# A change to a kernel

A Trainium2 kernel in raw Bass for eight cores. Each change is traced through the code before it is run; then its result is given, and at the end why.

## The inputs

From the reference program:

~~~python
kernel_name = 'mk_adj_preln_d4_adj_r2_ff6ac5'
~~~

The reference program's inputs, by name, type and shape, before any split over the cores:

~~~text
x: float32 [8, 1024, 128]
adj: int32 [1024, 1024]
L0_gnn_Wq: float32 [128, 128]
L0_gnn_bq: float32 [128]
L0_gnn_Wk: float32 [128, 128]
L0_gnn_bk: float32 [128]
L0_gnn_Wv: float32 [128, 128]
L0_gnn_bv: float32 [128]
L0_gnn_Wo: float32 [128, 128]
L0_gnn_bo: float32 [128]
L0_gnn_gamma: float32 [128]
L0_gnn_beta: float32 [128]
L1_gnn_W: float32 [128, 128]
L1_gnn_a: float32 [256, 1]
L2_gnn_W: float32 [128, 128]
L2_gnn_a: float32 [256, 1]
L3_gnn_mlp1_w: float32 [128, 256]
L3_gnn_mlp1_b: float32 [256]
L3_gnn_mlp2_w: float32 [256, 128]
L3_gnn_mlp2_b: float32 [128]
L3_gnn_W_fc: float32 [256, 256]
L3_gnn_a_fc: float32 [512, 1]
L3_gnn_W_hand: float32 [128, 128]
L3_gnn_a_hand: float32 [256, 1]
~~~

## The kernel

This version passes the check below. Parts that the changes do not touch are left out, as marked.

~~~python
import math
from contextlib import ExitStack
import concourse.bass as bass
from concourse import mybir
F32 = mybir.dt.float32
F32R = mybir.dt.float32r
BF16 = mybir.dt.bfloat16
I32 = mybir.dt.int32
ALU = mybir.AluOpType
ACT = mybir.ActivationFunctionType
AX_X = mybir.AxisListType.X
P = 128
N = 1024
F = 128
NT = N // P
PAIRS = NT // 2
PW = 2 * P
HEADS = 4
D = F // HEADS
HALF = 512
HALF_TILES = HALF // P
QC = 4
PIECES = ((0, HALF, 8, 0), (HALF, PW, 4, 8), (HALF + PW, PW, 4, 12))
UNITS = 16
GROUPS = ((0, 4), (4, 4), (8, 4), (12, 2), (14, 2))
LAST = 2
ADJ_RING = 4
# ... lines 28 to 44 left out
LOWEST_WEIGHT = math.exp(-2.0 * CLIP)
SCORE_SCALE = 1.0 / math.sqrt(D)
S1, MINUS_S1, STEEP_S1 = F, F + 1, F + 2
FE = F + 3
def layout(widths):
    at, out = 0, {}
    for name, w in widths:
        out[name] = slice(at, at + w)
        at += w
    return out, at
FIRST, FIRST_W = layout([("wq", F), ("wk", F), ("wv", F), ("bv", F), ("bq", 1), ("bk", 1)])
LATER, LATER_W = layout(
# ... lines 57 to 68 left out
class Norm:
# ... lines 70 to 105 left out
    def vector_scale(self, dve, t):
        dve.wait_ge(self.rstd_made, t + 1)
        dve.tensor_scalar(self.y[:, t, :], self.x[:, t, :], self.mv[:, t, 0:1], self.rstd[:, t:t + 1],
                          ALU.subtract, ALU.mult).then_inc(self.y_made, 1)
    def vector_minus_mr(self, dve, t0, t1):
        dve.wait_ge(self.rstd_made, t1)
        dve.scalar_tensor_tensor(out=self.minus_mr[:, t0:t1], in0=self.mv[:, t0:t1, 0], scalar=-1.0,
                                 in1=self.rstd[:, t0:t1], op0=ALU.mult, op1=ALU.mult).then_inc(self.minus_mr_made, t1 - t0)
    def scalar_relu_scale(self, act, t):
        act.wait_ge(self.minus_mr_made, t + 1)
        act.activation(self.y[:, t, :], self.x[:, t, :], ACT.Relu, bias=self.minus_mr[:, t:t + 1],
# ... lines 117 to 122 left out
class Gat:
    def __init__(self, c, tag, k, kind, x, x_in, x_out, norm, ps, w, nbias, shared, hT=None, hT_made=None):
        self.k, self.kind, self.x, self.x_in, self.x_out, self.norm = k, kind, x, x_in, x_out, norm
# ... lines 126 to 143 left out
        self.t_made = c.sem(f"{tag}_t_made")
        self.pr_made = c.sem(f"{tag}_pr_made")
        self.turn_done = c.sem(f"{tag}_turn_done")
        self.prT_made = c.sem(f"{tag}_prT_made")
        self.weighed = c.sem(f"{tag}_weighed")
        self.rden_made = c.sem(f"{tag}_rden_made")
        if kind != "hand":
# ... lines 151 to 155 left out
        if kind == "hand":
            self.cut_made = c.sem(f"{tag}_cut_made")
            self.exp2_made = c.sem(f"{tag}_exp2_made")
# ... lines 159 to 172 left out
    def tensor_s2(self, pe, p):
        pe.wait_ge(self.hT_made, p + 1)
        if self.shares(p):
            pe.wait_ge(self.H_made, p - self.preps + 1)
        pe.matmul(self.prep(p)[0][:, 0:PW], self.w["s2_wide"][:, self.k, :], self.hT[:, p * PW:(p + 1) * PW], start=True,
                  stop=True).then_inc(self.s2_done, 1)
    def tensor_H(self, pe, p):
        if self.shares(p):
            pe.wait_ge(self.H_made, p - self.preps + 1)
        if self.kind == "hand" and p < self.own:
            pe.wait_ge(self.s2_made, p + 1)
        for q in range(2):
            t = 2 * p + q
            last = pe.matmul(self.prep(p)[1][:, q * FE:(q + 1) * FE], self.hT[:, t * P:(t + 1) * P],
                             self.w["later"][:, LATER[f"W{self.k}"]], start=True, stop=True)
        last.then_inc(self.H_done, 1)
# ... lines 189 to 191 left out
    def scalar_s2(self, act, p):
        act.wait_ge(self.s2_done, p + 1)
        act.activation(self.s2row[:, p * PW:(p + 1) * PW], self.prep(p)[0][:, 0:PW], ACT.Copy).then_inc(self.s2_made, 1)
    def scalar_H(self, act, p):
        act.wait_ge(self.H_done, p + 1)
        act.activation(self.H[:, 2 * p:2 * p + 2, :], self.prep(p)[1][:, 0:2 * FE].rearrange("p (t f) -> p t f", t=2),
                       ACT.Copy).then_inc(self.H_made, 1)
# ... lines 199 to 201 left out
    def vector_max(self, dve, t):
        if t == 0:
            dve.wait_ge(self.s2_made, PAIRS)
            dve.wait_ge(self.w["nbias_made"], NT)
        if t >= 2:
            dve.wait_ge(self.t_made, t - 1)
        dve.tensor_tensor_reduce(self.m["y"][:, t % 2, :], self.s2row[:], self.nbias[:, t, :], 0.25, LOWEST,
                                 ALU.subtract, ALU.max, self.u[:, t:t + 1]).then_inc(self.y_max, 1)
    def vector_shift(self, dve, t):
        dve.wait_ge(self.y_max, t + 1)
        dve.wait_ge(self.H_made, t // 2 + 1)
        one = slice(t, t + 1)
        dve.scalar_tensor_tensor(out=self.below[:, one], in0=self.u[:, one], scalar=-4.0 * SLOPE,
                                 in1=self.H[:, t, STEEP_S1:STEEP_S1 + 1], op0=ALU.mult,
                                 op1=ALU.add).then_inc(self.below_made, 1)
    def vector_scores(self, dve, t):
        one = slice(t, t + 1)
        if t >= 2:
            dve.wait_ge(self.pr_made, t - 1)
        dve.scalar_tensor_tensor(out=self.m["t"][:, t % 2, :], in0=self.s2row[:],
                                 scalar=self.H[:, t, MINUS_S1:MINUS_S1 + 1], in1=self.m["y"][:, t % 2, :],
                                 op0=ALU.max, op1=ALU.add).then_inc(self.t_made, 1)
        dve.wait_ge(self.below_made, t + 1)
        dve.scalar_tensor_tensor(out=self.shift[:, one], in0=self.u[:, one], scalar=-4.0, in1=self.below[:, one],
                                 op0=ALU.mult, op1=ALU.min).then_inc(self.shift_made, 1)
    def vector_rden(self, dve, t):
        dve.wait_ge(self.pr_made, t + 1)
        dve.reciprocal(self.rden[:, t:t + 1], self.den[:, t:t + 1]).then_inc(self.rden_made, 1)
    def vector_finish(self, dve, t):
        m = self.m
        if self.kind == "plain":
            dve.wait_ge(self.weighed, t + 1)
            dve.wait_ge(self.rden_made, t + 1)
            dve.scalar_tensor_tensor(out=self.x[:, t, :], in0=self.acc(t), scalar=self.rden[:, t:t + 1],
                                     in1=self.x[:, t, :], op0=ALU.mult, op1=ALU.add).then_inc(self.x_out, 1)
        elif self.kind == "elu":
            dve.wait_ge(self.out_made, t + 1)
            dve.scalar_tensor_tensor(out=m["part"][:, t, :], in0=m["ev"][:, t, :], scalar=1.0, in1=m["rv"][:, t, :],
                                     op0=ALU.min, op1=ALU.add).then_inc(self.rest_made, 1)
            dve.wait_ge(self.rest_made, t + 1)
            dve.scalar_tensor_tensor(out=self.x[:, t, :], in0=m["part"][:, t, :], scalar=-1.0, in1=self.x[:, t, :],
                                     op0=ALU.add, op1=ALU.add).then_inc(self.x_out, 1)
        else:
            dve.wait_ge(self.exp2_made, t + 1)
            dve.wait_ge(self.rest_made, t + 1)
            dve.tensor_tensor(m["part"][:, t, :], m["part"][:, t, :], m["ev"][:, t, :],
                              ALU.add).then_inc(self.sum_made, 1)
            dve.wait_ge(self.sum_made, t + 1)
            dve.scalar_tensor_tensor(out=self.x[:, t, :], in0=m["part"][:, t, :], scalar=0.0, in1=self.x[:, t, :],
                                     op0=ALU.max, op1=ALU.add).then_inc(self.x_out, 1)
# ... lines 252 to 257 stand in the diff
                self.vector_max(dve, t)
                self.vector_shift(dve, t)
# ... lines 260 to 272 stand in the diff
        act.wait_ge(self.shift_made, t + 1)
        if t >= 3:
            act.wait_ge(self.turn_done, t - 2)
        act.activation(m["pr"][:, t % 3, :], m["t"][:, t % 2, :], ACT.Exp, bias=self.shift[:, t:t + 1], scale=STEEP,
                       accum_out=self.den[:, t:t + 1]).then_inc(self.pr_made, 1)
    def scalar_evacuate(self, act, t):
        act.wait_ge(self.turn_done, t + 1)
        if t >= 2:
            act.wait_ge(self.weighed, t - 1)
        act.activation(self.m["prT"][:, t % 2, :], self.turned(t), ACT.Copy).then_inc(self.prT_made, 1)
    def scalar_outs(self, act, t):
        if self.kind == "plain":
            return
        act.wait_ge(self.weighed, t + 1)
        act.wait_ge(self.rden_made, t + 1)
        one = self.rden[:, t:t + 1]
# ... lines 289 to 298 stand in the diff
                self.scalar_exp(act, t)
            if 0 <= t - 1 < NT:
                self.scalar_evacuate(act, t - 1)
            if t < NT:
                early(t)
            if 0 <= t - 2 < NT:
# ... lines 305 to 312 stand in the diff
        if t == 0:
            pe.wait_ge(self.H_made, PAIRS)
        if t >= 2:
            pe.wait_ge(self.prT_made, t - 1)
        for j in range(NT):
            last = pe.transpose(self.turned(t)[:, j * P:(j + 1) * P], self.m["pr"][:, t % 3, j * P:(j + 1) * P],
                                self.w["ident"])
        last.then_inc(self.turn_done, 1)
    def tensor_warm(self, pe):
        pe.wait_ge(self.H_made, PAIRS)
        for made, count in ((self.y_max, 1), (self.t_made, 1)):
# ... lines 324 to 330 left out
    def tensor_weigh(self, pe, t):
        pe.wait_ge(self.prT_made, t + 1)
        if t >= 2:
            pe.wait_ge(self.x_out if self.kind == "plain" else self.out_made, t - 1)
        for j in range(NT):
            last = pe.matmul(self.acc(t), self.m["prT"][:, t % 2, j * P:(j + 1) * P], self.H[:, j, 0:F],
                             start=(j == 0), stop=(j == NT - 1))
        last.then_inc(self.weighed, 1)
    def tensor(self, pe, early, late):
        self.tensor_warm(pe)
        for t in range(NT + 7):
# ... lines 342 to 348 left out
            late(t)
# ... lines 350 to 354 left out
class Fc:
    def __init__(self, c, tag, x_in, norm, ps, w, big, shared):
# ... lines 357 to 362 left out
        self.F_row = self.f1row
# ... lines 364 to 366 left out
        self.E = c.sb(f"{tag}_E", [P, NT])
        self.D = c.sb(f"{tag}_D", [P, NT])
        self.prT = big
        self.rden = c.sb(f"{tag}_rden", [P, NT])
        self.v, self.ev, self.g, self.g2T = shared
# ... lines 372 to 386 left out
        self.F_cut = c.sem(f"{tag}_F_cut")
        self.prT_made = c.sem(f"{tag}_prT_made")
# ... lines 389 to 392 left out
        self.cut_made = c.sem(f"{tag}_cut_made")
        self.exp2_made = c.sem(f"{tag}_exp2_made")
# ... lines 395 to 418 left out
    def scalar_o1(self, act, p):
        act.wait_ge(self.o1_done, p + 1)
        b1 = self.w["later"][:, LATER["b1"]]
        for c in range(2):
            act.activation(self.o1T[:, c, p * PW:(p + 1) * PW], self.o1_ps(p)[:, c, :], ACT.Relu,
                           bias=b1[:, c:c + 1]).then_inc(self.o1_made, 1)
    def tensor_H(self, pe, t):
        pe.wait_ge(self.o1_made, 2 * (t // 2) + 2)
        if 1 <= t < 4:
            pe.wait_ge(self.H_made, t)
        wfc = self.w["later"][:, LATER["wfc"]].rearrange("p (c n) -> p c n", c=2)
        for c in range(2):
            last = pe.matmul(self.H_ps(t), self.o1T[:, c, t * P:(t + 1) * P], wfc[:, c, :], start=(c == 0), stop=(c == 1))
        last.then_inc(self.H_done, 1)
    def scalar_H(self, act, t):
        act.wait_ge(self.H_done, t + 1)
        act.activation(self.H[:, t, 0:W2 + 1], self.H_ps(t), ACT.Copy).then_inc(self.H_made, 1)
# ... lines 436 to 443 left out
        act.activation(self.f1row[:, p * PW:(p + 1) * PW], self.f1_ps(p), ACT.Copy).then_inc(self.f1_made, 1)
    def vector_factors(self, dve):
        dve.wait_ge(self.H_made, NT)
        dve.tensor_reduce(self.f2max[:], self.H[:, :, 0], AX_X, ALU.max).then_inc(self.f2max_made, 1)
        dve.wait_ge(self.G_made, 1)
        dve.tensor_scalar(self.mG[:, 0:1], self.G[:], -STEEP, None, ALU.mult).then_inc(self.mG_made, 1)
        dve.tensor_scalar(self.mG[:, 1:2], self.G[:], -SLOPE, None, ALU.mult).then_inc(self.mG_made, 1)
        for k in range(2):
            half = slice(k * HALF, (k + 1) * HALF)
# ... lines 453 to 464 stand in the diff
    def scalar_factors(self, act):
        act.wait_ge(self.mG_made, 2)
        act.wait_ge(self.f1_made, PAIRS)
        act.activation(self.E[:], self.H[:, :, 0], ACT.Exp, bias=self.mG[:, 0:1], scale=STEEP).then_inc(self.ED_made, 1)
        act.activation(self.D[:], self.H[:, :, 0], ACT.Exp, bias=self.mG[:, 1:2], scale=SLOPE).then_inc(self.ED_made, 1)
        for k in range(2):
            half = slice(k * HALF, (k + 1) * HALF)
            act.activation(self.F_row[:, half], self.f1row[:, half], ACT.Exp, bias=self.mG[:, 0:1],
                           scale=-STEEP).then_inc(self.F_made, 1)
    def vector_v(self, dve, t):
        acc = self.acc(t)
        dve.wait_ge(self.acc_done, t + 1)
        dve.reciprocal(self.rden[:, t:t + 1], acc[:, W2:W2 + 1]).then_inc(self.rden_made, 1)
        dve.wait_ge(self.rden_made, t + 1)
        if t >= 3:
            dve.wait_ge(self.g_made, t - 2)
        dve.tensor_scalar(self.v[:, t % 3, :], acc[:, 0:W2], self.rden[:, t:t + 1], None,
                          ALU.mult).then_inc(self.v_made, 1)
    def vector_cut(self, dve, t):
        dve.wait_ge(self.exp1_made, t + 1)
        ev = self.ev[:, t % 3, :]
        dve.tensor_scalar(ev, ev, 1.0, None, ALU.min).then_inc(self.cut_made, 1)
    def vector_g(self, dve, t):
        dve.wait_ge(self.exp2_made, t + 1)
        if t >= 3:
            dve.wait_ge(self.gT_done, t - 2)
        dve.scalar_tensor_tensor(out=self.g[:, t % 3, :], in0=self.v[:, t % 3, :], scalar=0.0,
                                 in1=self.ev[:, t % 3, :], op0=ALU.max, op1=ALU.add).then_inc(self.g_made, 1)
    def vector_g2T(self, dve, t):
        dve.wait_ge(self.gT_done, t + 1)
        dve.scalar_tensor_tensor(out=self.g2T[:, :, t * P:(t + 1) * P], in0=self.gT_ps(t), scalar=-1.0,
                                 in1=self.o1T[:, :, t * P:(t + 1) * P], op0=ALU.add,
# ... lines 497 to 511 stand in the diff
            act.wait_ge(self.g_made, t - 2)
        act.activation(self.ev[:, t % 3, :], self.v[:, t % 3, :], ACT.Exp).then_inc(self.exp1_made, 1)
    def scalar_exp2(self, act, t):
        act.wait_ge(self.cut_made, t + 1)
        ev = self.ev[:, t % 3, :]
        act.activation(ev, ev, ACT.Exp, bias=self.w["minus1"][:]).then_inc(self.exp2_made, 1)
    def scalar_o2T(self, act, p):
        act.wait_ge(self.m2_done, p + 1)
        act.activation(self.o2T[:, p * PW:(p + 1) * PW], self.m2_ps(p), ACT.Relu,
                       bias=self.w["later"][:, LATER["b2"]]).then_inc(self.o2T_made, 1)
    def scalar_o2(self, act, p):
        act.wait_ge(self.nat_done, p + 1)
        act.activation(self.o2m1[:, 2 * p:2 * p + 2, :], self.m2_ps(p).rearrange("p (t f) -> p t f", t=2), ACT.Identity,
# ... lines 525 to 543 stand in the diff
        for j in range(NT):
            if t % HALF_TILES == 0:
                pe.wait_ge(self.prT_made, t // HALF_TILES * NT + j + 1)
            last = pe.matmul(self.acc(t), self.prT[:, j, t * P:(t + 1) * P], self.H[:, j, 1:W2 + 2], start=(j == 0),
                             stop=(j == NT - 1))
        last.then_inc(self.acc_done, 1)
    def tensor_gT(self, pe, t):
        pe.wait_ge(self.g_made, t + 1)
        if t >= 2:
            pe.wait_ge(self.g2T_made, t - 1)
        for c in range(2):
            last = pe.transpose(self.gT_ps(t)[:, c, :], self.g[:, t % 3, c * P:(c + 1) * P], self.w["ident"])
        last.then_inc(self.gT_done, 1)
    def tensor_mlp2(self, pe, p):
        pe.wait_ge(self.g2T_made, 2 * p + 2)
        if 1 <= p < PAIRS - 1:
            pe.wait_ge(self.o2_made, p)
        w2 = self.w["later"][:, LATER["w2"]].rearrange("p (c n) -> p c n", c=2)
        for c in range(2):
            last = pe.matmul(self.m2_ps(p), w2[:, c, :], self.g2T[:, c, p * PW:(p + 1) * PW], start=(c == 0), stop=(c == 1))
        last.then_inc(self.m2_done, 1)
    def tensor_nat(self, pe, p):
        pe.wait_ge(self.o2T_made, p + 1)
        for q in range(2):
            t = 2 * p + q
            last = pe.transpose(self.m2_ps(p)[:, q * P:(q + 1) * P], self.o2T[:, t * P:(t + 1) * P], self.w["ident"])
# ... lines 570 to 588 stand in the diff
        self.front = [("k", 1, 0), ("v", 1, 0)]
        self.at = [[] for _ in range(UNITS + 1)]
        self.late = [[] for _ in range(UNITS + 1)]
        self.at[0] += [("q", 1, 0)]
        self.at[2] += [("setup", 0, 0)]
        for g in range(3):
            u = QC * (g + 1) + 1
            self.at[u] += [("sumsT", g, 0)]
            if g == 0:
                self.at[u + 1] += [("rows", g, 0)]
                self.late[u + 1] += [("R", g, 0), ("R", g, 1)]
                self.at[u + 2] += [("R", g, 2), ("R", g, 3)]
                continue
            self.late[u] += [("rows", g, 0)]
# ... lines 603 to 605 left out
        self.late[13] += [("O", 0, 0)]
        self.late[15] += [("sumsT", 3, 0), ("R", 2, 2)]
        self.late[16] += [("rows", 3, 0), ("sumsT", 4, 0), ("R", 2, 3), ("R", 3, 0), ("rows", 4, 0), ("R", 3, 1),
                          ("R", 4, 0), ("R", 4, 1), ("O", 1, 0)]
        order = self.pre + self.front + [j for u in range(UNITS + 1) for j in self.at[u] + self.late[u]]
# ... lines 611 to 629 left out
class Attention:
    def __init__(self, c, tmp, tag, x, x_out, norm, y, ps, w, clip_high, adj, first, nbias):
        sb = lambda name, shape, dt=F32: c.sb(f"{tag}_{name}", shape, dt, tmp)
        self.x, self.x_out, self.norm, self.y = x, x_out, norm, y
        self.psum = ps
# ... lines 635 to 637 left out
        self.high_wide = flat[:, 0:NT * HALF].rearrange("p (c n) -> p c n", n=HALF)
        self.high_narrow = flat[:, NT * HALF:NT * N].rearrange("p (q c n) -> p q c n", q=2, n=PW)
        self.jobs = Jobs()
        self.hot = sb("hot", [P, QC - 1 + D])
# ... lines 642 to 646 left out
        self.wt = sb("wt", [P, WT_RING, HEADS, HALF])
        self.ctxu = sb("ctxu", [P, 2, QC, HALF])
        self.sums_sb = sb("sums_sb", [P, HALF])
        self.rec = sb("rec", [P, HALF_TILES, HEADS, QC])
        self.recT = sb("recT", [P, 2, HALF_TILES, P])
        self.recR = sb("recR", [P, 2, HALF], F32R)
        self.select = sb("select", [P, QC, P], F32R)
        self.total = sb("total", [P, 2, HALF])
        self.part = sb("part", [P, PARTS, HALF])
# ... lines 656 to 684 left out
    def tensor_job(self, pe, job):
        kind, k, h = job
        i, dst = self.jobs.index[job], self.res(job)
        w, first = self.w, self.first
        cols = slice(k * HALF, (k + 1) * HALF)
# ... lines 690 to 693 left out
        if kind == "turn":
            pe.wait_ge(self.norm.y_made, HALF_TILES * (k + 1))
            for t in range(HALF_TILES):
                last = pe.transpose(dst[:, t * P:(t + 1) * P], self.y[:, HALF_TILES * k + t, :], w["ident"])
        elif kind in "qk":
            self.wait_used(pe, ("turn", k, 0))
            last = pe.matmul(dst, first[:, FIRST["w" + kind]], self.hT[:, cols], start=True, stop=True)
        elif kind == "v":
            self.wait_used(pe, ("turn", k, 0))
            for t in range(HALF_TILES):
                n = (HALF_TILES * k + t) * P
                last = pe.matmul(dst[:, t * P:(t + 1) * P], self.hT[:, n:n + P], first[:, FIRST["wv"]], start=True,
                                 stop=True)
        elif kind == "setup":
# ... lines 708 to 719 left out
        elif kind == "sumsT":
            pe.wait_ge(self.sums_out, k + 1)
            for t in range(HALF_TILES):
                last = pe.transpose(dst[:, t * P:(t + 1) * P], self.sums_sb[:, t * P:(t + 1) * P], w["ident"])
        elif kind == "R":
            self.wait_used(pe, ("rows", k, 0))
            last = pe.matmul(dst, self.select[:, h, :], self.recR[:, k % 2, :], start=True, stop=True)
        elif kind == "rows":
            pe.wait_ge(self.rec_split, 2 * k + 2)
            for t in range(HALF_TILES):
                last = pe.transpose(dst[:, t * P:(t + 1) * P], self.recT[:, k % 2, t, :], w["ident"])
        else:
            pe.wait_ge(self.added, ADDS[k])
            start, width, _, _ = PIECES[k]
            for t in range(width // P):
                for s in range(HALF // width):
                    at = s * width + t * P
                    last = pe.matmul(dst[:, t * P:(t + 1) * P], self.total[:, k, at:at + P], w["later"][:, LATER["wo"]],
                                     start=(s == 0), stop=((s + 1) * width == HALF))
# ... lines 739 to 756 left out
    def chunks(self, u):
        piece = max(p for p, (_, _, _, unit) in enumerate(PIECES) if unit <= u)
        start, width, _, unit = PIECES[piece]
        per = HALF // width
        return start, width, [per * (u - unit) + s for s in range(per)]
    def tensor_scores(self, pe, u):
# ... lines 763 to 768 left out
        elif u == HALF_TILES:
            self.wait_used(pe, ("k", 1, 0))
        elif u == NT:
            self.wait_used(pe, ("q", 1, 0))
        for s, c in enumerate(chunks):
            for h in range(HEADS):
                own = slice(h * D, (h + 1) * D)
                last = pe.matmul(self.scores[:, h, s * width:(s + 1) * width], self.qkT["k"][own, c * P:(c + 1) * P],
                                 self.qkT["q"][own, start:start + width], start=True, stop=True,
                                 tile_position=(h * D, 0))
        last.then_inc(self.qk_done, 1)
    def tensor_context(self, pe, u):
# ... lines 781 to 785 left out
        elif u > 0:
# ... lines 787 to 791 left out
        elif u == HALF_TILES:
            self.wait_used(pe, ("v", 1, 0))
        ctx = self.context_bank(u)
        for s, c in enumerate(chunks):
            cols = slice(s * width, (s + 1) * width)
            for h in range(HEADS):
                pe.matmul(ctx[h * D:(h + 1) * D, cols], self.vn[:, c, h * D:(h + 1) * D],
                          self.wt[:, u % WT_RING, h, cols], start=True, stop=True, tile_position=(0, h * D))
        if i == 0 and g > 0:
            pe.wait_ge(self.sums_out, g)
        for h in range(HEADS):
            last = pe.matmul(self.sums[h * D:(h + 1) * D, :], self.hot[:, QC - 1 - i:QC - 1 - i + D],
                             self.wt[:, u % WT_RING, h, :], start=(i == 0), stop=(i == GROUPS[g][1] - 1),
                             tile_position=(0, h * D))
        last.then_inc(self.pv_done, 1)
    def tensor(self, pe):
        pe.wait_ge(self.w["ident_made"], 1)
        for made, count in ((0, 3 * WARM), (HALF_TILES, WARM)):
# ... lines 810 to 820 left out
        for u in range(UNITS + 1):
# ... lines 822 to 831 left out
            for j in self.jobs.late[u]:
# ... lines 833 to 835 left out
    def scalar_exp(self, act, u):
        for p in range(2):
            act.wait_ge(self.qk_done, u + 1)
            if u >= WT_RING:
                act.wait_ge(self.pv_done, u - WT_RING + 1)
            act.activation(self.wt[:, u % WT_RING, 2 * p:2 * p + 2, :], self.scores[:, 2 * p:2 * p + 2, :], ACT.Exp,
                           bias=self.w["minus_clip"][:], scale=SCORE_SCALE).then_inc(self.exp_made, 1)
# ... lines 843 to 855 left out
    def scalar_job(self, act, job):
        kind, k, h = job
        if kind in ("turn", "q", "setup", "rows"):
            act.wait_ge(self.work_full, self.jobs.full(job))
        if kind == "turn":
            act.activation(self.hT[:, k * HALF:(k + 1) * HALF], self.res(job),
                           ACT.Relu).then_inc(self.work_used[self.jobs.bank(job)], 1)
        elif kind == "q":
            act.activation(self.qkT["q"][:, k * HALF:(k + 1) * HALF], self.res(job), ACT.Identity,
                           bias=self.first[:, FIRST["bq"]]).then_inc(self.work_used[self.jobs.bank(job)], 1)
        elif kind == "rows":
# ... lines 867 to 870 left out
        elif kind == "setup":
            act.activation(self.setup[:], self.res(job)[:, 0:2 * GATS + 4],
                           ACT.Copy).then_inc(self.work_used[self.jobs.bank(job)], 1)
    def scalar_edge(self, act, c):
        act.wait_ge(self.w["adj_here"][c % ADJ_RING], 16 * (c // ADJ_RING + 1))
        act.activation(self.high_wide[:, c, :], self.adj[:, c % ADJ_RING, 0:HALF], ACT.Identity,
                       bias=self.w["lowest"][:], scale=1.0 - LOWEST_WEIGHT).then_inc(self.wide_made, 1)
    def scalar_nbias(self, act, t):
        act.wait_ge(self.w["adj_here"][t % ADJ_RING], 16 * ((NT + t) // ADJ_RING + 1))
        act.activation(self.nbias[:, t, :], self.adj[:, t % ADJ_RING, :], ACT.Relu, bias=self.w["far"][:],
                       scale=-FAR).then_inc(self.w["nbias_made"], 1)
    def scalar(self, act, next_norm):
        act.wait_ge(self.consts_made, 7)
        act.activation(self.first_exp[:], self.w["minus1"][:], ACT.Exp)
        for j in self.jobs.pre:
            if j == ("q", 0, 0):
                act.wait_ge(self.w["first_here"], 16)
            self.scalar_job(act, j)
        self.scalar_exp(act, 0)
        for u in range(UNITS + 1):
            if u > 1:
                self.scalar_sums(act, u - 2)
                self.scalar_context(act, u - 2)
            if WIDE_BY_ACT <= u + 1 < NT:
                self.scalar_edge(act, u + 1)
            if u + 1 < UNITS:
                self.scalar_exp(act, u + 1)
            if NBIAS_AT <= u < NBIAS_AT + NT - NBIAS_LATE:
                self.scalar_nbias(act, u - NBIAS_AT)
            if u < UNITS:
                for j in self.jobs.at[u] + self.jobs.late[u]:
                    self.scalar_job(act, j)
        self.scalar_sums(act, UNITS - 1)
        self.scalar_job(act, ("rows", 3, 0))
        self.scalar_context(act, UNITS - 1)
        self.scalar_job(act, ("rows", 4, 0))
        for t in range(NT - NBIAS_LATE, NT):
            self.scalar_nbias(act, t)
        for t in range(HALF_TILES):
            next_norm.scalar_relu_scale(act, t)
    def vector_edge(self, dve, c):
        dve.wait_ge(self.w["adj_here"][c % ADJ_RING], 16 * (c // ADJ_RING + 1))
        second = self.adj[:, c % ADJ_RING, HALF:N].rearrange("p (q n) -> p q n", q=2)
        if c < WIDE_BY_ACT:
            dve.tensor_scalar(self.high_wide[:, c, :], self.adj[:, c % ADJ_RING, 0:HALF], 0, LOWEST_WEIGHT, ALU.is_gt,
                              ALU.max).then_inc(self.wide_made, 1)
        dve.tensor_scalar(self.high_narrow[:, :, c, :], second, 0, LOWEST_WEIGHT, ALU.is_gt,
                          ALU.max).then_inc(self.narrow_made, 1)
    def vector_clip(self, dve, u, p):
        start, width, chunks = self.chunks(u)
        dve.wait_ge(self.exp_made, 2 * u + p + 1)
        dve.wait_ge(self.wide_made if width == HALF else self.narrow_made, chunks[-1] + 1)
        wt = self.wt[:, u % WT_RING, 2 * p:2 * p + 2, :]
        if width == HALF:
            high = self.high_wide[:, chunks[0]:chunks[0] + 1, :]
        else:
            high = self.high_narrow[:, (start - HALF) // PW, chunks[0]:chunks[0] + 2, :].rearrange("p (o c) n -> p o (c n)", o=1)
        high = high.broadcast_to([P, 2, HALF])
        dve.scalar_tensor_tensor(out=wt, in0=wt, scalar=LOWEST_WEIGHT, in1=high, op0=ALU.max,
                                 op1=ALU.min).then_inc(self.wt_made, 1)
    def vector_job(self, dve, job):
        kind, k, h = job
        if kind in ("turn", "q", "setup", "rows"):
            return
        res, used = self.res(job), self.work_used[self.jobs.bank(job)]
        tiles = slice(HALF_TILES * k, HALF_TILES * (k + 1))
        if kind == "k":
            dve.wait_ge(self.work_full, self.jobs.full(job))
            dve.tensor_scalar(self.qkT["k"][:, k * HALF:(k + 1) * HALF], res, self.first[:, FIRST["bk"]], None,
# ... lines 940 to 943 left out
        if kind == "v":
            dve.tensor_tensor(self.vn[:, tiles, :], rows,
                              self.first[:, FIRST["bv"]].rearrange("p (o f) -> p o f", o=1).broadcast_to([P, HALF_TILES, F]),
                              ALU.add).then_inc(used, 1)
        elif kind == "sumsT":
            n = GROUPS[k][1]
            dve.reciprocal(self.rec[:, :, :, 0:n],
                           res.rearrange("p (t h i) -> p t h i", t=HALF_TILES, h=HEADS)[:, :, :, 0:n]).then_inc(used, 1)
            self.vector_split(dve, k)
        elif kind == "R":
# ... lines 954 to 964 left out
            dve.tensor_tensor(dst, res, self.ctxu[:, g % 2, i, :], ALU.mult).then_inc(used, 1)
        else:
            start, width, _, _ = PIECES[k]
            tiles = slice(start // P, (start + width) // P)
# ... lines 969 to 994 left out
    def vector_hb(self, dve, k):
        tiles = slice(HALF_TILES * k, HALF_TILES * (k + 1))
        dve.wait_ge(self.norm.y_made, HALF_TILES * (k + 1))
        dve.wait_ge(self.w["later_here"], 16)
        bo = self.w["later"][:, LATER["bo"]].rearrange("p (o f) -> p o f", o=1).broadcast_to([P, HALF_TILES, F])
        dve.scalar_tensor_tensor(out=self.hb[:, tiles, :], in0=self.y[:, tiles, :], scalar=0.0, in1=bo, op0=ALU.max,
                                 op1=ALU.add).then_inc(self.hb_made, 1)
    def vector_centre(self, dve, t):
        dve.wait_ge(self.z_norm.mv_made, t + 1)
        dve.scalar_tensor_tensor(out=self.z[:, t, :], in0=self.z[:, t, :], scalar=self.z_norm.mv[:, t, 0:1],
                                 in1=self.w["later"][:, LATER["gamma"]], op0=ALU.subtract,
                                 op1=ALU.mult).then_inc(self.zg_made, 1)
    def vector_x(self, dve, t):
# ... lines 1008 to 1010 left out
        dve.scalar_tensor_tensor(out=self.x[:, t, :], in0=self.z[:, t, :], scalar=self.z_norm.rstd[:, t:t + 1],
                                 in1=self.xb[:, t, :], op0=ALU.mult, op1=ALU.add).then_inc(self.x_out, 1)
    def vector(self, dve, next_norm):
        self.norm.vector_statistics(dve, 0, HALF_TILES)
        for t in range(HALF_TILES):
            self.norm.vector_scale(dve, t)
        self.norm.vector_statistics(dve, HALF_TILES, NT)
        for t in range(HALF_TILES, NT):
# ... lines 1019 to 1028 left out
        for u in range(UNITS + 1):
# ... lines 1030 to 1039 left out
            if u < UNITS:
                for j in self.jobs.late[u]:
                    self.vector_job(dve, j)
            if u < UNITS - 1:
                for kind, g, i in self.jobs.late[u]:
# ... lines 1045 to 1048 left out
            if u == 13:
                self.z_norm.vector_statistics(dve, 0, HALF_TILES)
                for t in range(HALF_TILES):
                    self.vector_centre(dve, t)
        self.vector_tail(dve, next_norm)
    def vector_tail(self, dve, next_norm):
        z_norm = self.z_norm
        second, third = range(HALF_TILES, HALF_TILES + LAST), range(NT - LAST, NT)
# ... lines 1057 to 1066 left out
        for t in range(HALF_TILES):
            self.vector_x(dve, t)
        next_norm.vector_statistics(dve, 0, HALF_TILES)
        job("O", 1, 0)
        z_norm.vector_statistics(dve, second[0], second[-1] + 1)
        next_norm.vector_minus_mr(dve, 0, HALF_TILES)
        for t in second:
# ... lines 1074 to 1079 left out
        for t in second:
# ... lines 1081 to 1083 left out
        next_norm.vector_statistics(dve, second[0], second[-1] + 1)
# ... lines 1085 to 1087 left out
        for t in range(HALF_TILES, NT):
            next_norm.vector_scale(dve, t)
    def gpsimd(self, pool, next_norm):
# ... lines 1091 to 1096 left out
        pool.memset(w["minus1"][:], -1.0).then_inc(self.consts_made, 1)
# ... lines 1098 to 1102 left out
        for t in (0, HALF_TILES):
            self.norm.gpsimd_rstd(pool, w["minus_half"], t, t + HALF_TILES)
# ... lines 1105 to 1107 left out
        for i in range(QC):
            pool.tensor_tensor(self.select[:, i, :].rearrange("p (h d) -> p h d", h=HEADS),
                               heads[:, :, 0, i:i + 1].broadcast_to([P, HEADS, D]),
                               heads[:, :, 1, i:i + 1].broadcast_to([P, HEADS, D]), ALU.add).then_inc(self.select_made, 1)
# ... lines 1112 to 1116 left out
        second, third = (HALF_TILES, NT - LAST), (NT - LAST, NT)
        for norm, (t0, t1) in ((self.z_norm, (0, HALF_TILES)), (next_norm, (0, HALF_TILES)), (self.z_norm, second),
                               (self.z_norm, third), (next_norm, second), (next_norm, third)):
            norm.gpsimd_rstd(pool, w["minus_half"], t0, t1)
    def gpsimd_setup(self, pool):
        w = self.w
        self.wait_used(pool, ("setup", 0, 0))
        for g in range(GATS):
            wide = w["later"][:, LATER[f"W{g}"]]
            for col, by in ((S1, 1.0), (MINUS_S1, -1.0), (STEEP_S1, STEEP)):
                pool.tensor_scalar(wide[:, col:col + 1], self.setup[:, 2 * g:2 * g + 1], by, 0.0, ALU.mult,
# ... lines 1128 to 1137 left out
def program(nc, x_in, adj_in, adjT_in, first_in, later_in, out):
    with ExitStack() as ctx:
# ... lines 1140 to 1147 left out
        w = {"later": later, "ident_t": ident, "ident": ident[:], "s2_wide": c.sb("s2_wide", [P, GATS, P]),
             "f1_wide": c.sb("f1_wide", [P, 2, P]), "minus1": c.sb("minus1", [P, 1]), "far": bounds[:, 0:1],
# ... lines 1150 to 1159 left out
        psum = ctx.enter_context(nc.psum_tensor("psum", [P, 8, HALF], F32))
        norm0 = Norm(c, "ln0", x, y, x_loaded)
        norm1 = Norm(c, "ln1", x, y, x1, by_act=HALF_TILES)
# ... lines 1163 to 1166 left out
        def gat_ps(*preps, last=None):
            own = PAIRS if last is None else PAIRS - 1
# ... lines 1169 to 1184 left out
        hand = Gat(c, "hand", 2, "hand", x, x3, x4, None, gat_ps((7, 7), last=(1, 2)), w, nbias, shared, fc.o2T, fc.o2T_made)
        for name, n in (("y", 2), ("t", 2), ("pr", 3), ("prT", 2)):
            shared[name] = c.sb(f"gat_{name}", [P, n, N])
        for name in ("ev", "rv", "part"):
            shared[name] = c.sb(f"gat_{name}", [P, NT, F])
        fc.v, fc.ev, fc.g = (c.sb(f"fc_{n}", [P, 3, W2]) for n in ("v", "ev", "g"))
# ... lines 1191 to 1194 left out
        def _(sp):
            def load_adj(dram, t):
                sp.dma_start(adj[:, t % ADJ_RING, :], dram[t * P:(t + 1) * P, :]).then_inc(adj_here[t % ADJ_RING], 16)
            for k in range(2):
                tiles = slice(HALF_TILES * k, HALF_TILES * (k + 1))
                sp.dma_start(x[:, tiles, :], rows(x_in)[:, tiles, :]).then_inc(x_here[k], 16)
            sp.dma_start(first[:], first_in).then_inc(w["first_here"], 16)
            for k in range(2):
                sp.wait_ge(x_here[k], 16)
                sp.sem_inc(x_loaded, HALF_TILES)
# ... lines 1205 to 1219 left out
            for p in range(PAIRS):
                sp.wait_ge(x4, 2 * p + 2)
                sp.dma_start(rows(out)[:, 2 * p:2 * p + 2, :], x[:, 2 * p:2 * p + 2, :]).then_inc(stored, 16)
            sp.wait_ge(stored, 16 * PAIRS)
        @block.gpsimd
        def _(pool):
            att.gpsimd(pool, norm1)
            pool.wait_ge(x1, NT)
            pool.memset(fc.H[:, :, W2 + 1:W2 + 2], 1.0).then_inc(w["ones_made"], 1)
            for t in range(NT):
                norm2.gpsimd_rstd(pool, w["minus_half"], t, t + 1)
# ... lines 1231 to 1236 stand in the diff
        def _(dve):
            def norm_behind(norm):
                def before(i):
                    if 0 <= i - 1 < NT:
                        norm.vector_stats(dve, i - 1)
                    if EAGER <= i - 1 < NT:
                        norm.vector_mean(dve, i - 1)
                        norm.vector_eps(dve, i - 1, i)
                        if i - 1 == EAGER:
                            norm.vector_scale(dve, i - 2)
                        norm.vector_scale(dve, i - 1)
                def after(i):
                    if 0 <= i - 1 < EAGER:
                        norm.vector_mean(dve, i - 1)
                    if 0 <= i - 2 < EAGER - 1:
                        norm.vector_scale(dve, i - 2)
                    if 0 <= i - 1 < EAGER:
                        norm.vector_eps(dve, i - 1, i)
                return before, after
            att.vector(dve, norm1)
# ... lines 1257 to 1263 stand in the diff
        @block.scalar
        def _(act):
            def gat_early(nxt):
                def early(t):
                    if (p := pair_at(t, 7)) is not None:
                        nxt.scalar_products(act, p)
                    if (p := pair_at(t, 6)) is not None:
                        nxt.scalar_hT(act, p)
# ... lines 1272 to 1288 left out
            for p in range(2, PAIRS):
                gat1.scalar_hT(act, p)
            for p in range(2, PAIRS):
                gat1.scalar_s2(act, p)
            for p in range(2, PAIRS):
# ... lines 1294 to 1296 left out
            fc.scalar_hT(act, 1)
            fc.scalar_hT(act, 2)
            fc.scalar_o1(act, 1)
            for p in range(1, PAIRS):
                if p + 2 < PAIRS:
                    fc.scalar_hT(act, p + 2)
                if p + 1 < PAIRS:
                    fc.scalar_o1(act, p + 1)
                for t in (2 * p, 2 * p + 1):
# ... lines 1306 to 1312 stand in the diff
                def early(t):
                    if (p := pair_at(t, 6)) is not None:
                        nxt.tensor_turn(pe, p)
                return early
            def gat_late(nxt):
                def late(t):
                    if (p := pair_at(t, 6)) is not None:
                        nxt.tensor_products(pe, p)
                return late
# ... lines 1322 to 1344 left out
            for p in range(2, PAIRS):
                gat1.tensor_turn(pe, p)
            for p in range(2, PAIRS):
                gat1.tensor_s2(pe, p)
            for p in range(2, PAIRS):
# ... lines 1350 to 1355 left out
            for p in range(1, PAIRS):
                if p + 2 < PAIRS:
                    fc.tensor_turn(pe, p + 2)
                if p + 1 < PAIRS:
# ... lines 1360 to 1363 left out
            fc.tensor(pe, hand)
            hand.tensor(pe, lambda t: None, lambda t: None)
# ... lines 1366 to 1407 left out
~~~

## The check

Each version is built for the chip and then run in the instruction-level simulator with its race detector on. The run must end, and the outputs must be finite and agree with the reference within bounds. A version can fail by a data race, a semaphore race, a deadlock, NaN or inf, wrong values, a read of memory that it has not written, or a refusal by the build. The simulator fills memory that was never written with NaN and refuses most reads of bytes that still belong to an earlier tile.

## Change 1, to the kernel above

~~~diff
--- before.py
+++ after.py
@@ -252,6 +252,20 @@
     def vector_cut(self, dve, t):
         dve.wait_ge(self.out_made, t + 1)
         dve.tensor_scalar(self.m["ev"][:, t, :], self.m["ev"][:, t, :], 1.0, None, ALU.min).then_inc(self.cut_made, 1)
+    def vector_hand(self, dve):
+        for t in range(NT):
+            self.vector_max(dve, t)
+            self.vector_shift(dve, t)
+            self.vector_scores(dve, t)
+            if t >= 1:
+                self.vector_rden(dve, t - 1)
+        for t in range(5):
+            self.vector_cut(dve, t)
+        self.vector_rden(dve, NT - 1)
+        for t in range(NT):
+            if t >= 5:
+                self.vector_cut(dve, t)
+            self.vector_finish(dve, t)
     def vector(self, dve, before, after):
         for t in range(NT + 6):
             if t < NT:
@@ -260,13 +274,10 @@
                 self.vector_scores(dve, t)
             if 1 <= t <= NT:
                 self.vector_rden(dve, t - 1)
-            if self.kind == "hand" and 0 <= t - 3 < NT:
-                self.vector_cut(dve, t - 3)
-            lag = 4 if self.kind == "hand" else 3
-            before(t - lag)
-            if 0 <= t - lag < NT:
-                self.vector_finish(dve, t - lag)
-            after(t - lag)
+            before(t - 3)
+            if 0 <= t - 3 < NT:
+                self.vector_finish(dve, t - 3)
+            after(t - 3)
     def scalar_exp(self, act, t):
         m = self.m
         act.wait_ge(self.t_made, t + 1)
@@ -289,10 +300,24 @@
         act.activation(self.m["ev"][:, t, :], self.acc(t), ACT.Exp, scale=one)
         act.activation(self.m["rv"][:, t, :], self.acc(t), ACT.Relu, scale=one).then_inc(self.out_made, 1)
     def scalar_exp2(self, act, t):
-        if self.kind == "hand":
-            act.wait_ge(self.cut_made, t + 1)
-            ev = self.m["ev"][:, t, :]
-            act.activation(ev, ev, ACT.Exp, bias=self.w["minus1"][:]).then_inc(self.exp2_made, 1)
+        act.wait_ge(self.cut_made, t + 1)
+        ev = self.m["ev"][:, t, :]
+        act.activation(ev, ev, ACT.Exp, bias=self.w["minus1"][:]).then_inc(self.exp2_made, 1)
+    def scalar_hand(self, act):
+        for t in range(NT):
+            self.scalar_exp(act, t)
+            if t >= 1:
+                self.scalar_evacuate(act, t - 1)
+            if t >= 2:
+                self.scalar_outs(act, t - 2)
+        for t in range(3):
+            self.scalar_exp2(act, t)
+        self.scalar_evacuate(act, NT - 1)
+        self.scalar_outs(act, NT - 2)
+        for t in range(3, NT - 1):
+            self.scalar_exp2(act, t)
+        self.scalar_outs(act, NT - 1)
+        self.scalar_exp2(act, NT - 1)
     def scalar(self, act, early, late):
         for t in range(NT + 7):
             if t < NT:
@@ -305,8 +330,6 @@
                 self.scalar_outs(act, t - 2)
             if t >= NT:
                 early(t)
-            if 0 <= t - 3 < NT:
-                self.scalar_exp2(act, t - 3)
             late(t)
     def tensor_turned(self, pe, t):
         pe.wait_ge(self.pr_made, t + 1)
@@ -453,12 +476,13 @@
             dve.wait_ge(self.F_made, k + 1)
             dve.tensor_scalar(self.F_row[:, half], self.F_row[:, half], 1.0, None, ALU.min).then_inc(self.F_cut, 1)
         dve.wait_ge(self.ED_made, 2)
-        for k in range(2):
-            dve.wait_ge(self.F_cut, k + 1)
-            half = slice(k * HALF, (k + 1) * HALF)
-            for j in range(NT):
-                dve.tensor_scalar(self.prT[:, j, half], self.F_row[:, half], self.E[:, j:j + 1], self.D[:, j:j + 1],
-                                  ALU.max, ALU.mult).then_inc(self.prT_made, 1)
+        for j in range(NT):
+            self.vector_prT(dve, 0, j)
+    def vector_prT(self, dve, k, j):
+        half = slice(k * HALF, (k + 1) * HALF)
+        dve.wait_ge(self.F_cut, k + 1)
+        dve.tensor_scalar(self.prT[:, j, half], self.F_row[:, half], self.E[:, j:j + 1], self.D[:, j:j + 1],
+                          ALU.max, ALU.mult).then_inc(self.prT_made, 1)
     def gpsimd_G(self, pool):
         pool.wait_ge(self.f2max_made, 1)
         pool.partition_all_reduce(self.G[:], self.f2max[:], P, bass.bass_isa.ReduceOp.max).then_inc(self.G_made, 1)
@@ -497,15 +521,20 @@
                                  op1=ALU.add).then_inc(self.g2T_made, 1)
     def vector(self, dve):
         self.vector_factors(dve)
-        for t in range(NT + 3):
-            if 0 <= t - 1 < NT:
-                self.vector_cut(dve, t - 1)
-            if 0 <= t - 3 < NT:
-                self.vector_g2T(dve, t - 3)
-            if 0 <= t - 2 < NT:
-                self.vector_g(dve, t - 2)
-            if t < NT:
-                self.vector_v(dve, t)
+        for t in range(NT):
+            second = range(HALF_TILES * t, HALF_TILES * t + HALF_TILES) if t < 2 else ()
+            for j in second[0:1]:
+                self.vector_prT(dve, 1, j)
+            self.vector_v(dve, t)
+            for j in second[1:2]:
+                self.vector_prT(dve, 1, j)
+            if t >= 1:
+                self.vector_g2T(dve, t - 1)
+            self.vector_cut(dve, t)
+            for j in second[2:4]:
+                self.vector_prT(dve, 1, j)
+            self.vector_g(dve, t)
+        self.vector_g2T(dve, NT - 1)
     def scalar_exp1(self, act, t):
         act.wait_ge(self.v_made, t + 1)
         if t >= 3:
@@ -525,19 +554,23 @@
                        bias=self.w["minus1"][:]).then_inc(self.o2_made, 1)
     def scalar(self, act, hand):
         self.scalar_factors(act)
-        for t in range(NT + 4):
-            if t < NT:
-                self.scalar_exp1(act, t)
-            if 0 <= t - 1 < NT:
-                self.scalar_exp2(act, t - 1)
-            p = (t - 4) // 2
-            if 0 <= p < PAIRS and t % 2 == 0:
+        for t in range(NT):
+            self.scalar_exp1(act, t)
+            self.scalar_exp2(act, t)
+            p, late = divmod(t - 3, 2)
+            if p >= 0 and not late:
                 self.scalar_o2T(act, p)
-            p = (t - 5) // 2
-            if 0 <= p < PAIRS and t % 2 == 1:
+            elif p >= 0:
                 hand.scalar_s2(act, p)
                 self.scalar_o2(act, p)
                 hand.scalar_H(act, p)
+        hand.scalar_s2(act, 2)
+        self.scalar_o2T(act, 3)
+        self.scalar_o2(act, 2)
+        hand.scalar_s2(act, 3)
+        hand.scalar_H(act, 2)
+        self.scalar_o2(act, 3)
+        hand.scalar_H(act, 3)
     def tensor_weigh(self, pe, t):
         if t >= 4:
             pe.wait_ge(self.v_made, t - 3)
@@ -570,19 +603,25 @@
         last.then_inc(self.nat_done, 1)
     def tensor(self, pe, hand):
         pe.wait_ge(self.w["ones_made"], 1)
-        for t in range(NT + 4):
-            if t < NT:
-                self.tensor_weigh(pe, t)
-            if 0 <= t - 2 < NT:
-                self.tensor_gT(pe, t - 2)
-            p = (t - 4) // 2
-            if 0 <= p < PAIRS and t % 2 == 0:
+        for t in range(NT):
+            self.tensor_weigh(pe, t)
+            if t >= 1:
+                self.tensor_gT(pe, t - 1)
+            p, late = divmod(t - 3, 2)
+            if p >= 0 and not late:
                 self.tensor_mlp2(pe, p)
-            p = (t - 5) // 2
-            if 0 <= p < PAIRS and t % 2 == 1:
+            elif p >= 0:
                 hand.tensor_s2(pe, p)
                 self.tensor_nat(pe, p)
                 hand.tensor_H(pe, p)
+        self.tensor_gT(pe, NT - 1)
+        hand.tensor_s2(pe, 2)
+        self.tensor_mlp2(pe, 3)
+        self.tensor_nat(pe, 2)
+        hand.tensor_s2(pe, 3)
+        hand.tensor_H(pe, 2)
+        self.tensor_nat(pe, 3)
+        hand.tensor_H(pe, 3)
 class Jobs:
     def __init__(self):
         self.pre = [("turn", 0, 0), ("q", 0, 0), ("k", 0, 0), ("v", 0, 0), ("turn", 1, 0)]
@@ -1231,6 +1270,7 @@
             for t in range(NT):
                 norm3.gpsimd_rstd(pool, w["minus_half"], t, t + 1)
             fc.gpsimd_G(pool)
+            pool.wait_ge(hand.t_made, NT)
             for t in range(NT):
                 hand.gpsimd_rest(pool, t, fc.o2m1, fc.o2_made, t // 2 + 1)
         @block.vector
@@ -1257,7 +1297,7 @@
             gat1.vector(dve, *norm_behind(norm2))
             gat2.vector(dve, *norm_behind(norm3))
             fc.vector(dve)
-            hand.vector(dve, lambda i: None, lambda i: None)
+            hand.vector_hand(dve)
         def pair_at(t, lag):
             p = (t - lag) // 2
             return p if 0 <= p < PAIRS and (t - lag) % 2 == 0 else None
@@ -1306,7 +1346,7 @@
                     fc.scalar_H(act, t)
                 fc.scalar_f1(act, p)
             fc.scalar(act, hand)
-            hand.scalar(act, lambda t: None, lambda t: None)
+            hand.scalar_hand(act)
         @block.tensor
         def _(pe):
             def gat_early(nxt):
~~~

### Trace

1. Hunks in order.
 - Gat: new `vector_hand` (sems `y_max`, `below_made`, `t_made`, `shift_made`, `rden_made`, `cut_made`, `sum_made`, `x_out`).
 - `Gat.vector`: lag fixed at 3, hand's cut removed.
 - `scalar_exp2`: loses its `kind` guard. New `scalar_hand`. `Gat.scalar` loses its exp2 call.
 - Fc `vector_factors`: only half 0 of `prT`; `vector_prT` split out.
 - `Fc.vector`: new order, with half 1 of `prT` spread over t = 0, 1 and lags shortened.
 - `Fc.scalar`, `Fc.tensor`: shorter lags, unrolled tails for pairs 2 and 3 (`m2_ps`, hand's prep banks).
 - Pool: `pool.wait_ge(hand.t_made, NT)` before `gpsimd_rest`.
 - Block calls now name `vector_hand` and `scalar_hand`.

2. Do plain and elu layers change? Their lag was already 3. `scalar_exp2` did nothing for them, so deleting its call removes nothing, and `exp2_made` exists only where `kind == "hand"`. `vector`'s remaining body is the same sequence.

3. `prT` count. The PE waits `prT_made, t // HALF_TILES * NT + j + 1`: 1..8 while t = 0, 9..16 while t = 4. Factors emit (0,0)..(0,7), giving 8. `second` is `range(0, 4)` at t=0 and `range(4, 8)` at t=1; slices 0:1, 1:2, 2:4 emit j = 0,1,2,3 then 4,5,6,7. The order is ascending, so count 8+j+1 means (1,j) is done. No second-half write can be counted as a first-half one, since all eight of half 0 precede it on the Vector queue. Reads: `F_row` by `F_cut, k + 1`; E and D by `ED_made, 2`, waited earlier on the same queue.

4. Can the shortened Fc loop lock? First trip t=0: PE weigh(0) needs prT_made 8, available from factors. Vector v(0) gets acc_done 1; Scalar exp1(0) needs v_made 1; cut(0) needs exp1_made 1; exp2(0) needs cut_made 1; g(0) needs exp2_made 1. Each producer sits earlier on its queue than anything needing the result.
 t=1: PE weigh(1), then gT(0) with g_made 1; Vector v(1), then g2T(0) with gT_done 1. Closed.
 t=3: PE weigh(3), gT(2) (g_made 3, g2T_made 1), then mlp2(0) needing g2T_made 2. g2T(1) is in Vector trip 2 and its gT(1) in PE trip 2. Scalar trip 3 does exp1(3), exp2(3), o2T(0) with m2_done 1. Vector's g(3) needs only exp2(3), which is ahead of o2T(0).

5. Middle trip t=4: `divmod(1, 2)` is (0, 1). PE: weigh(4) (v_made 1, prT_made 16), gT(3) (g_made 4), s2(0) (o2T_made 1), nat(0), H(0) waiting s2_made 1. Scalar: exp1(4), exp2(4), s2(0), o2(0), H(0). H(0)'s wait is met by s2(0), which comes first there. For t<3 the quotient is -1, so nothing runs. t=5: mlp2(1) needs g2T_made 4, from Vector trip 4, and o2_made 1, from Scalar trip 4. t=7: mlp2(2) needs g2T_made 6 (trip 6) and o2_made 2 (Scalar trip 6).

6. Tail. PE: gT(7), s2(2), mlp2(3), nat(2), s2(3), H(2), nat(3), H(3). Scalar: s2(2), o2T(3), o2(2), s2(3), H(2), o2(3), H(3).
 gT(7): g_made 8 and g2T_made 6, both reached. s2(2): o2T_made 3 from Scalar trip 7; if it shares a bank, H_made of at most 3 - preps, with H(0) and H(1) complete by Scalar trip 6. mlp2(3): g2T_made 8 from Vector's last g2T(7). o2T(3): m2_done 4. nat(2): o2T_made 3. s2(3): o2T_made 4. H(2): s2_made 3, Scalar's first tail item. Then nat(3) and H(3). Counters advance in pair order on every semaphore: o2_made 3, 4; s2_made 3, 4; H_made 3, 4. No cycle.

7. PSUM in that tail: mlp2(3) now precedes nat(2) and o2(2). Could `m2_ps(3)` be `m2_ps(2)`'s bank? The definition is left out. The guard `1 <= p < PAIRS - 1` exempts pair 3, and before the change too nothing made mlp2(3) wait for o2(2)'s read: H(2) waited only H_made 2 and s2_made 3, which both precede o2(2). A shared bank would already have conflicted in the version that passes, so the banks differ.
 If it is an old acc or gT bank, `pe.wait_ge(self.g2T_made, 2 * p + 2)` = 8 covers it: g2T(7) is the last reader of a gT bank and follows v(7), the last reader of an acc bank.
 Hand pair 3 uses `last=(1, 2)`; s2(3) waits o2T_made 4, later still. H(2) in bank 7 waits for s2(2)'s evacuation. The Trainium skill's PSUM page makes two engines on one bank a collision even at different columns; each same-bank hand-over traced has a semaphore.

8. Rings of three. v(3) waits g_made 1, exp1(3) waits g_made 1, g(3) waits gT_done 1. At t=7 these are g_made 5 and gT_done 5, all from earlier trips. Slots t%3 are safe with the unchanged waits. gT's two buffers: gT(t) waits g2T_made t-1.

9. Hand's first part. Vector t=0: max, shift, scores; t≥1 adds rden(t-1). Scalar: exp(t), evacuate(t-1), outs(t-2), the same relative order as the shared loop. exp(7) needs shift_made 8, from Vector t=7, whose scores(7) needs pr_made 6. outs(5) at t=7 needs rden_made 6, given at Vector t=6, and weighed 6, whose weigh(5) needs out_made 4 and prT_made 6, both earlier. The PE loop's dispatch lines are left out but unchanged, and Scalar offers exp, evacuate and outs in the old order.

10. Could the removed interleaving lock the finish?
 Vector: cut(0..4) need out_made 1..5; Scalar's loop supplies 6. Then rden(7) needs pr_made 8.
 Scalar: exp2(0..2) need cut_made 3, evacuate(7) needs turn_done 8 and weighed 6, outs(6) needs rden_made 7 and weighed 7. exp2(3), exp2(4) use cut_made 4, 5, already there.
 Vector: finish(0..4) need exp2_made up to 5. cut(5) needs out_made 6, finish(5) exp2_made 6. cut(6) needs out_made 7, from outs(6), which is ahead of exp2(3). exp2(6) takes cut_made 7. outs(7) needs rden_made 8 (rden(7) precedes finish) and weighed 8, whose weigh(7) needs out_made 6. cut(7) takes out_made 8, then exp2(7), finish(7). It drains.

11. Does Pool's new wait close a cycle? `t_made` reaches 8 in Vector's first loop, whose waits are y_max, H_made, below_made, pr_made, t_made, s2_made and nbias_made. None depends on `rest_made`, which only finish waits for, after the loop. Pool work that fc needs, `gpsimd_G`, is placed before the wait. `ev`, `rv` and `part` are `[P, NT, F]`, so delaying the Pool's rest reuses no slot.

12. `f1row` and `big` may alias other storage, and their allocation is left out. Later half-1 writes finish in Vector trip 1; hand's first writes, s2(0) at Scalar trip 4, come after exp2(3), which depends through cut(3) on later Vector work. Weigh(4..7) is complete before hand's Vector work, which waits s2_made 4. No operand kind is new: the tensor_scalar forms are unchanged, and no tensor or space is added.

13. Weighing: every changed queue drains, and counts ascend as their waits assume. The riskiest new access is mlp2(3) ahead of nat(2) and o2(2); `pe.wait_ge(self.g2T_made, 2 * p + 2)` together with the separate bank implied by the pair-3 exemption closes it. The left-out bank maps are the remaining doubt. The forecast is a pass.

Verdict before the run: it passes the check (chance of passing: 87 in 100).

### Result

The version passed the check. It also gave the right result on a Trainium2 chip.

## Why change 1 passed

A near version failed with a data race:

~~~text
PsumBankConflict: PSUM bank conflict (core 0): PE WRITE(psum) and the earlier Activation READ(psum) both use PSUM bank 0, partitions 0-31, and nothing orders them: the earlier instruction is Activation instruction #214 and engine PE is only synchronized with Activation instructions through #213.
Prior Instruction I-1814 : ACT Activation wait:S[fc_nat_done]>=4 out=[dt.float32@fc_o2_less_1_set+768:[[1024, 128], [1, 256]]] in=[dt.float32@psum_set:[[4096, 128], [1, 256]], dt.float32@minus1_set:[[1, 128], [1, 1]], 1, 0] func=ActivationFunctionType.Identity  update:S[fc_o2_made]++1
[cut]
~~~

From that version to this one:

~~~diff
--- before.py
+++ after.py
@@ -570,6 +570,6 @@
         hand.scalar_s2(act, 3)
         hand.scalar_H(act, 2)
+        self.scalar_o2(act, 3)
         hand.scalar_H(act, 3)
-        self.scalar_o2(act, 3)
     def tensor_weigh(self, pe, t):
         if t >= 4:
@@ -621,6 +621,6 @@
         hand.tensor_s2(pe, 3)
         hand.tensor_H(pe, 2)
+        self.tensor_nat(pe, 3)
         hand.tensor_H(pe, 3)
-        self.tensor_nat(pe, 3)
 class Jobs:
     def __init__(self):
~~~

The place that the near version broke is the hand-over from fc's last pair to hand's attention. In this version Scalar runs `self.scalar_o2(act, 3)` and then `hand.scalar_H(act, 3)`. The first thing `hand.tensor` does is `pe.wait_ge(self.H_made, PAIRS)` in `tensor_warm`. ScalarE is strict FIFO, so the count of 4 from `scalar_H(3)` also covers the read by `scalar_o2(3)`.

The near version had those two lines the other way round. Its message names the read: `fc_nat_done` >= 4, output at +768, which is `o2(3)`, reading PSUM bank 0 as Activation #214. PE was synchronized only through #213, which is `scalar_H(3)`, the instruction just ahead. `H_made` thus no longer covered the read. The PE write is cut from the message; likely it is hand's first bank-0 write after that wait, in `tensor_warm` or `tensor_turned(0)`.

The rule, from the PSUM page and the message, is that two engines on one bank and quadrant must be ordered. The PE hunk runs `nat(3)` ahead of `H(3)`, matching Scalar's order; moving only one of the two hunks is not run.

The trace in hindsight. One detail is false: step 5 says that the quotient is -1 for t<3, but at t=0 `divmod(-3, 2)` gives (-2, 1). It is negative either way, so nothing runs and the conclusion stands. Step 4's "needs only exp2(3)" leaves out g(3)'s wait for gT_done 1, which step 8 names and which trip 1 has met. Steps 3 to 6 and 9 to 11 carried the pass; their other counts hold on recount. Step 6 printed the right tail order but asked only about cycles, and step 7 checked banks inside the tail, not who writes `m2_ps(3)`'s bank next. The hand-over that the near version broke, `o2(3)` before `H(3)` under `H_made` 4, was never closed, and step 13 named mlp2(3) as the riskiest access instead. Steps 7 and 12 rested on left-out bank and alias lines; step 7 argued from the earlier pass. The message now puts pair 3 in bank 0, and the pass removes that doubt for this schedule; the chip result was also right.

To carry over. When the tail of one phase is reordered, find every count that PE has waited for by the time the next phase reuses a PSUM bank, and check that each last read of that bank stands at or ahead of one of the counted increments that a compute instruction makes on its own engine, or is ordered before the reuse by another wait.
